# A change to a kernel

A Trainium2 kernel in raw Bass. Each change is traced through the code before it is run; then its result is given, and at the end why.

## The inputs

From the reference program:

~~~python
kernel_name = 'mk_adj_preln_d2_adj_64_abb032'
_drawn_inputs = setup_inputs
def setup_inputs(seed: int = 0):
    np.random.seed(seed)
    _w = jnp.asarray
    def _rec_inputs():
        import jax
        import jax.numpy as jnp
        _gk = jax.random.key(seed)
        x = -0.006082 + 1.001 * jax.random.normal(jax.random.fold_in(_gk, 1), (8192, 64), jnp.float32)
        _a = jax.random.bernoulli(jax.random.fold_in(_gk, 2), 0.000976562, (8192, 8192))
        _a = jnp.logical_or(_a, jnp.swapaxes(_a, -1, -2))
        _a = jnp.logical_or(_a, jnp.eye(8192, dtype=bool))
        adj = _a.astype(jnp.int32)
        return x, adj
    x, adj = _rec_inputs()
    def _L0_gnn_setup():
        import jax, jax.numpy as jnp
        import numpy as np
        ALPHA = 0.2
        NEG_INF = -9000000000000000.0
        key = jax.random.key(seed)
        k1, k2, k3, k4 = jax.random.split(key, 4)
        N, F_IN, F_OUT = (1024, 64, 64)
        h = jax.random.normal(k1, (N, F_IN), dtype=jnp.float32)
        adj = jax.random.randint(k2, (N, N), 0, 2, dtype=jnp.int32)
        lim_W = 1.414 * np.sqrt(6.0 / (F_IN + F_OUT))
        W = jax.random.uniform(k3, (F_IN, F_OUT), minval=-lim_W, maxval=lim_W, dtype=jnp.float32)
        lim_a = 1.414 * np.sqrt(6.0 / (2 * F_OUT + 1))
        a = jax.random.uniform(k4, (2 * F_OUT, 1), minval=-lim_a, maxval=lim_a, dtype=jnp.float32)
        return {'h': h, 'adj': adj, 'W': W, 'a': a}
    _L0_gnn_all = _L0_gnn_setup()
    _L0_gnn_in = {k: v for k, v in _L0_gnn_all.items() if k in ('W', 'a', )}
    del _L0_gnn_all
    def _L1_gnn_setup():
        import jax, jax.numpy as jnp
        import numpy as np
        N = 8192
        F_IN = 64
        F_OUT = 64
        ALPHA = 0.2
        NEG_INF = -9000000000000000.0
        key = jax.random.key(seed)
        k1, k2, k3, k4 = jax.random.split(key, 4)
        h = jax.random.normal(k1, (N, F_IN), dtype=jnp.float32)
        adj = jax.random.randint(k2, (N, N), 0, 2, dtype=jnp.int32)
        W = jax.random.normal(k3, (F_OUT, F_IN), dtype=jnp.float32) * (1.0 / np.sqrt(F_IN))
        a = jax.random.normal(k4, (2 * F_OUT,), dtype=jnp.float32) * (1.0 / np.sqrt(2 * F_OUT))
        return {'h': h, 'adj': adj, 'W': W, 'a': a}
    _L1_gnn_all = _L1_gnn_setup()
    _L1_gnn_in = {k: v for k, v in _L1_gnn_all.items() if k in ('W', 'a', )}
    del _L1_gnn_all
    return {
        "x": x,
        "adj": adj,
        "L0_gnn_W": _L0_gnn_in["W"],
        "L0_gnn_a": _L0_gnn_in["a"],
        "L1_gnn_W": _L1_gnn_in["W"],
        "L1_gnn_a": _L1_gnn_in["a"],
    }
def setup_inputs(seed=0):
    import zlib
    import numpy as np
    out = dict(_drawn_inputs(seed))
    spreads = {}
    factors = {}
    for name, (base, spread) in spreads.items():
        noise = np.random.default_rng([zlib.crc32(name.encode()), seed]).standard_normal(out[name].shape)
        drawn = base * np.exp(spread * noise) if base else spread * noise
        out[name] = jnp.asarray(drawn.astype(out[name].dtype))
    for name, factor in factors.items():
        out[name] = (out[name] * factor).astype(out[name].dtype)
    return out
~~~

## The kernel

This version passes the check below. Parts that the changes do not touch are left out, as marked.

~~~python
from contextlib import ExitStack
import numpy as np
import concourse.bass as bass
from concourse import mybir
ALU = mybir.AluOpType
ACT = mybir.ActivationFunctionType
AX = mybir.AxisListType
F32 = mybir.dt.float32
BF16 = mybir.dt.bfloat16
FP16 = mybir.dt.float16
FP8 = mybir.dt.float8e4
I32 = mybir.dt.int32
U16 = mybir.dt.uint16
U8 = mybir.dt.uint8
P = 128
LEAK = 0.2
EPS = 1e-5
BITS = 16
MARK = 0x40
MARKS = 0x4040
STEEP = 1e20
SPREAD = 12.0
# ... lines 23 to 28 stand in the diff
    GT = 4
    GROUP = GT * P
    GROUPS = N // GROUP
    GTS = (4, 8)
    LGROUPS = tuple(TILES // gt for gt in GTS)
    CTS = (8, 4)
    CHUNKS = tuple(TILES // ct for ct in CTS)
    UTS = (32, 16)
    UNPACKED = 2
    CPU = 4
    BLOCK = CTS[0] * GTS[0] * P
    LAYER = (0, LGROUPS[0] * CHUNKS[0])
    WPT = P // BITS
    LW = 1024
    LT = LW // P
    STEPS = N // LW
    GSTEPS = GT * STEPS
    PACE = GSTEPS // CHUNKS[0]
    AHEAD = 6 * PACE
# ... lines 48 to 50 left out
    H = F + 1
    PARTS = 2
    PIECE = PARTS * H
    COLS = (0, PIECE, 2 * PIECE, 3 * PIECE)
    TOP = 2.0 ** 14
    QT = TILES // 4
# ... lines 57 to 59 left out
    TOG = 4
# ... lines 61 to 65 left out
    FINISH = 6
# ... lines 67 to 71 left out
    def words_at(c, limit):
        done = [s + 1 for s in range(AHEAD + (c - 2) * PACE, AHEAD + (c - 1) * PACE) if (s + 1) % STEPS == 0]
# ... lines 74 to 91 left out
    def chunk(L, g, c):
        return g * CHUNKS[L] + (LAYER[L] + c)
    def where(L, r, e, side):
        if L == 0:
            return r, e
        q = 2 * r + e
        early = q < 3 * OWN_BANKS
        return q // 3 + (6 if early and side else 0), q % 3
    def last_in_bank(L, r, side):
        bank = where(L, r, 1, side)[0]
        return max(k for k in range(GTS[L]) if bank in (where(L, k, 0, side)[0], where(L, k, 1, side)[0]))
    with ExitStack() as ctx:
        def sb(name, shape, dt):
            return ctx.enter_context(nc.sbuf_tensor(name, shape, dt))
        def sem(name):
            return ctx.enter_context(nc.semaphore(name))
        x1 = nc.dram_tensor("x1_scratch", (N, F), F32)
# ... lines 109 to 111 left out
        psum = ctx.enter_context(nc.psum_tensor("psum", [P, 8, 512], F32))
# ... lines 113 to 138 left out
        wrow = sb("wrow", [F, 2, F], F32)
        wcol = sb("wcol", [F, 2, F], F32)
        acol = sb("acol", [F, 2, 2], F32)
        waug = sb("waug", [P, 2, 2, F + 2], F32)
        ones = sb("ones", [P, P], F32)
        mean = sb("mean", [P, TILES], F32)
        var = sb("var", [P, TILES], F32)
        std = sb("std", [P, TILES], F32)
        rstd = sb("rstd", [P, TILES], F32)
        sd = sb("sd", [P, TILES, 2], F32)
# ... lines 149 to 157 stand in the diff
        minus_d = sb("minus_d", [P, TILES], F32)
        bits = [work.rearrange("p (s j i) -> p s j i", s=UNPACKED, j=ut) for ut in UTS]
        tog = [toggle.rearrange("p (s j i) -> p s j i", s=TOG, j=ct) for ct in CTS]
        stage_f = stream.rearrange("p s w -> p (s w)").bitcast(F32)
        big = GTS[1]
# ... lines 163 to 172 left out
        sums_of = (sums0, sums1)
        total_of = (total0, total1)
        x_tiles = (x_tile0, x_tile1)
        y_tiles = (y_tile0, y_tile1)
        hneg_of = (hneg0, hneg1)
        th_of = (th0, th1)
        ex_of = (ex0, ex1)
        tmp_of = (tmp0, tmp1)
        rden_of = (rden0, rden1)
# ... lines 182 to 185 left out
        wh = work_f[:, 0:TILES * F].rearrange("p (t f) -> p t f", t=TILES)
# ... lines 187 to 199 left out
        LC = 8
        vlow = toggle[:, :].bitcast(F32).rearrange("p (c j) -> p c j", j=LW)
        vhigh = work_f[:, TILES * F:2 * TILES * F].rearrange("p (c j) -> p c j", j=LW)
        scores = [vlow[:, c, :] if c < LC // 2 else vhigh[:, c - LC // 2, :] for c in range(LC)]
        nat = natural.rearrange("p s w -> p (s w)").bitcast(U8)
        adj_chunk = nat[:, 0:4 * LW].bitcast(I32)
        masked_d = nat[:, 0:4 * LW].bitcast(F32)
        d_row = nat[:, 4 * LW:8 * LW].bitcast(F32)
        leaked = d_row
# ... lines 209 to 211 left out
        chunk_max = small[:, 2 * P:2 * P + LC]
        chunk_sum = small[:, 2 * P + LC:2 * P + 2 * LC]
        col = [small[:, 3 * P + k:3 * P + k + 1] for k in range(6)]
        s_cur, row_max, row_leak, minus_max, row_sum, row_inv = col
# ... lines 216 to 219 left out
        const_dve = sem("const_dve")
# ... lines 221 to 232 left out
        wh_mm = sem("wh_mm")
        s_turn = sem("s_turn")
        s_copied = sem("s_copied")
# ... lines 236 to 242 stand in the diff
        exp_ready = sem("exp_ready")
        whmean_mm = sem("whmean_mm")
        seed_step = sem("seed_step")
# ... lines 246 to 256 left out
        chunk_used = sem("chunk_used")
# ... lines 258 to 260 left out
        bank_done = sem("bank_done")
        bank_free = sem("bank_free")
        sums_free = sem("sums_free")
        neg_ready = sem("neg_ready")
        tanh_ready = sem("tanh_ready")
        finish_step = sem("finish_step")
# ... lines 267 to 272 stand in the diff
        gen_d_turn = pair("gen_d_turn")
        gen_d_copied = pair("gen_d_copied")
        gen_d_stored = pair("gen_d_stored")
        gen_x_in = pair("gen_x_in")
        gen_in = pair("gen_in")
        gen_masked = pair("gen_masked")
        gen_scores = pair("gen_scores")
        gen_probs = pair("gen_probs")
# ... lines 281 to 283 left out
        gen_neg = pair("gen_neg")
        gen_tanh = pair("gen_tanh")
        gen_y = pair("gen_y")
# ... lines 287 to 292 stand in the diff
            with eng.If(flag_value > 0):
                body()
        def settled(eng):
            eng.sem_inc(apart, 1)
        adj_t = adj.rearrange("(r p) (l w) -> r p l w", p=P, w=LW)
        block = ctx.enter_context(nc.Block())
        src_of = [x, x1[:, :]]
        dst_of = [x1[:, :], out]
        @block.sync
        def _(sp):
            sp.dma_start(wrow[:, 0, :], w0).then_inc(const_in, 16)
            sp.dma_start(wrow[:, 1, :], w1).then_inc(const_in, 16)
# ... lines 305 to 315 left out
            def move(L, g):
                gg = g + L * LGROUPS[0]
                gt = GTS[L]
                src = src_of[L].rearrange("(t p) f -> p t f", p=P)
                dst = dst_of[L].rearrange("(t p) f -> p t f", p=P)
                if not (isinstance(g, int) and gg == 0):
                    sp.wait_ge(finish_step, gg * FINISH)
                settled(sp)
                sp.dma_start(x_tiles[L][:, :, :], src[:, bass.ds(g * gt, gt), :]).then_inc(xt_in, 16)
                sp.wait_ge(y_ready, gg + 1)
                settled(sp)
                sp.dma_start(dst[:, bass.ds(g * gt, gt), :], y_tiles[L][:, :, :]).then_inc(y_stored, 16)
                sp.wait_ge(y_stored, (gg + 1) * 16)
                settled(sp)
            def load_row(L, g):
                gg = g + L * LGROUPS[0]
                rows = GTS[L] * P
# ... lines 333 to 335 left out
                sp.dma_start(into[:, g % 2, :] if isinstance(g, int) else into[:, bass.ds(g % 2, 1), :].rearrange("p o i -> p (o i)"),
                             s_dram[L:L + 1, bass.ds(g * rows, rows)].to_broadcast((P, rows))).then_inc(row_in, 16)
            def general(L):
# ... lines 339 to 341 left out
                with sp.Fori(0, TILES) as r:
                    sp.dma_start(x_gen, src_of[L].rearrange("(t p) f -> t p f", p=P)[bass.ds(r, 1)]
                                 .rearrange("t p f -> (t p) f")).then_inc(gen_x_in[L], 16)
                    for c in range(LC):
                        sp.wait_ge(gen_masked[L], r * LC + (c + 1))
                        settled(sp)
                        sp.dma_start(adj_chunk, adj_t[bass.ds(r, 1), :, c, :].rearrange("r p w -> (r p) w")
                                     ).then_inc(gen_in[L], 16)
                        sp.dma_start(d_row, d_dram[L:L + 1, c * LW:(c + 1) * LW].to_broadcast((P, LW))
                                     ).then_inc(gen_in[L], 16)
# ... lines 352 to 357 left out
            def replace(L, q0, q1, nth):
                rows = slice(q0 * QT * P, q1 * QT * P)
                sp.dma_start(dst_of[L][rows, :], y_general[L][rows, :]).then_inc(gen_fixed[L], 16)
                sp.wait_ge(gen_fixed[L], 16 * nth)
            load_x(0, 0, 4)
            sp.wait_ge(const_dve, 4)
# ... lines 364 to 368 left out
            with sp.Fori(2, GROUPS) as g:
                sp.wait_ge(masks_ready, (g - 1) * CHUNKS[0])
# ... lines 371 to 373 left out
            sp.wait_ge(conv, GROUPS * GSTEPS + STAGES)
# ... lines 375 to 384 left out
            with sp.Fori(2, LGROUPS[1]) as g:
                sp.wait_ge(masks_ready, (g - 1) * CHUNKS[1] + LAYER[1])
                settled(sp)
# ... lines 388 to 394 stand in the diff
            act.sem_inc(stored, 2)
            act.sem_inc(bank_free, GT)
            def store_words(g, k):
                r = g * GT + k
                act.wait_ge(packed, (r + 1) * STEPS + NAT)
                settled(act)
                nc.scalar.copy(words[:, :, bass.ds(r * WPT, WPT)],
                               psum[:, 4 + k % 2, 0:TILES * WPT].rearrange("p (t w) -> p t w", t=TILES)
# ... lines 403 to 409 left out
            def root(L, span):
# ... lines 411 to 413 left out
                nc.scalar.activation(std[:, t], var[:, t], ACT.Sqrt).then_inc(std_ready, 1)
            def rectify(L, b0, b1):
                for b in range(b0, b1):
                    act.wait_ge(turned, L * GROUPS + b + 1)
# ... lines 418 to 421 left out
            def prepare(L):
                act.wait_ge(s_turn, L + 1)
                nc.scalar.copy(s_turned, psum[0:TILES, TURN[L], 0:P]).then_inc(s_copied, 1)
# ... lines 425 to 428 left out
                nc.scalar.activation(uv[:, 1, :], zc[:, 3, :], ACT.Exp).then_inc(exp_ready, 1)
# ... lines 430 to 464 left out
            def signs(L, g, c):
# ... lines 466 to 470 left out
                for j in range(CTS[L] - own_tiles(L, g, c)):
                    t = c * CTS[L] + j
                    ins = nc.scalar.activation(tog[L][:, c % TOG, j, :], row, ACT.Relu,
                                               scale=STEEP, bias=steep_d[:, t:t + 1])
                ins.then_inc(sign_ready, 1)
            def take_sums(L, g, side):
                gt = GTS[L]
                act.wait_ge(sums_free, g + (L * LGROUPS[0] + 1))
                for r in range(gt):
                    last = last_in_bank(L, r, side)
                    if last < gt - 1:
                        act.wait_ge(bank_done, g * (gt - 1) + (L * LGROUPS[0] * (GTS[0] - 1) + last + 1))
                    else:
                        act.wait_ge(chunk_used, chunk(L, g, CHUNKS[L] - 1) + (TOG + 1))
                    settled(act)
                    for e in range(2):
                        bank, third = where(L, r, e, side)
                        ins = nc.scalar.activation(sums_of[L][:, r, PARTS * e:PARTS * (e + 1), :].rearrange("p k h -> p (k h)"),
                                                   psum[:, bank, COLS[third]:COLS[third + 1]], ACT.Copy,
                                                   scale=uv[:, e, bass.ds(g * GTS[L] + r, 1)])
                    ins.then_inc(bank_free, 1)
            def tanh(L, g):
                act.wait_ge(neg_ready, g + (L * LGROUPS[0] + 1))
                settled(act)
                nc.scalar.activation(th_of[L][:, :, :], hneg_of[L][:, :, :], ACT.Tanh, scale=0.5)
                nc.scalar.activation(ex_of[L][:, :, :], hneg_of[L][:, :, :], ACT.Exp).then_inc(tanh_ready, 1)
            def group(L, g, limit, first, side=0):
                act.wait_ge(row_in, (g + (L * LGROUPS[0] + 1)) * 16)
                for c in range(CHUNKS[L]):
# ... lines 500 to 503 left out
                    if not first:
                        if L == 0 and c == 1:
                            take_sums(0, g - 1, 0)
                        if L == 0 and c == 5:
                            tanh(0, g - 1)
                        if L == 1 and c == 2:
                            take_sums(1, g - 1, 1 - side)
                        if L == 1 and c == 13:
                            tanh(1, g - 1)
            act.wait_ge(const_dve, 2)
# ... lines 514 to 519 stand in the diff
            with act.Fori(1, GROUPS - 2) as g:
                group(0, g, ALL, False)
            group(0, GROUPS - 2, GSTEPS, False)
            group(0, GROUPS - 1, 0, False)
            take_sums(0, GROUPS - 1, 0)
            square_of(1, 0)
            square_of(1, 1)
            tanh(0, GROUPS - 1)
# ... lines 528 to 533 left out
            rectify(1, EARLY * QB, GROUPS)
            prepare(1)
            group(1, 0, 0, True)
            with act.Fori(0, LGROUPS[1] // 2 - 1) as h:
# ... lines 538 to 545 stand in the diff
            pool.wait_ge(const_pool, 1)
            nc.gpsimd.affine_select(out=ident[:, :], in_=ident[:, :], compare_op=ALU.not_equal, fill=1.0, base=0,
                                    pattern=[[-1, P]], channel_multiplier=1).then_inc(const_pool, 1)
            def load_adj(row_tile, first_step, steps=range(STEPS)):
                for s in steps:
                    slot = s % STAGES
                    pool.wait_ge(conv, first_step + (s + 1))
                    pool.dma_start(stage[:, slot, :], adj_t[bass.ds(row_tile, 1), :, s, :].rearrange("r p w -> (r p) w")
                                 ).then_inc(stage_in[slot], 16)
            def reduce_tops(L):
                pool.wait_ge(dmax_part, L + 1)
                nc.gpsimd.partition_all_reduce(top[:, :], tops[:, :], P,
                                               bass.bass_isa.ReduceOp.max).then_inc(dmax_ready, 1)
# ... lines 559 to 568 left out
        def _(dve):
            dve.sem_inc(conv, STAGES)
            dve.sem_inc(wh_free, 2)
            dve.sem_inc(parts_ready[0], 2)
            dve.sem_inc(parts_ready[1], 2)
            dve.sem_inc(sums_free, 1)
            links = [0]
            def link(ins):
                links[0] += 1
                ins.then_inc(chain, 1)
                dve.wait_ge(chain, links[0])
            def constants():
# ... lines 581 to 584 left out
                nc.vector.memset(seed_w[:, :], 0.0).then_inc(const_dve, 1)
# ... lines 586 to 592 left out
                link(nc.vector.tensor_reduce(packing_sum, hot.rearrange("p (b w e) -> p w b e", b=8, w=WPT), AX.XY,
                                             ALU.add))
                nc.vector.tensor_copy(pack_w[:, :], packing_sum).then_inc(const_dve, 1)
                dve.wait_ge(const_pe, 1)
                nc.vector.tensor_copy(wcol[:, :, :], psum[0:F, 0, 0:2 * F].rearrange("p (l f) -> p l f", l=2)
                                      ).then_inc(const_dve, 1)
                dve.wait_ge(const_pe, 2)
# ... lines 600 to 605 stand in the diff
                nc.vector.tensor_scalar(natural[:, s % NAT, :], stage[:, s % STAGES, :], 0.0, None,
                                        ALU.is_gt).then_inc(conv, 1)
            def centre(L, q):
                t = slice(q * QT, (q + 1) * QT)
                dve.wait_ge(x_in[q], 16 * (L + 1))
                link(nc.vector.tensor_reduce(mean[:, t], xall[L][:, t, :], AX.X, ALU.add))
                link(nc.vector.tensor_scalar(mean[:, t], mean[:, t], -1.0 / F, None, ALU.mult))
                nc.vector.tensor_tensor(xall[L][:, t, :], xall[L][:, t, :],
                                        mean[:, t].unsqueeze(2).to_broadcast((P, QT, F)),
                                        ALU.add).then_inc(centred, 1)
            def spread_of(L, q):
                t = slice(q * QT, (q + 1) * QT)
                dve.wait_ge(squared, 4 * L + q + 1)
                nc.vector.tensor_reduce(var[:, t], square[L][q], AX.X, ALU.add).then_inc(var_sums, 1)
            def variance(L, span):
# ... lines 621 to 623 left out
                nc.vector.tensor_scalar(var[:, t], var[:, t], 1.0 / F, EPS, ALU.mult, ALU.add).then_inc(var_ready, 1)
# ... lines 625 to 633 left out
            def take_wh(L, i):
                for k in range(QB):
# ... lines 636 to 638 left out
                    dve.wait_ge(wh_mm, b + (L * GROUPS + 1))
                    got = psum[:, PROJ[L] + k % 2, 0:GT * (F + 2)].rearrange("p (t f) -> p t f", t=GT)
                    t = bass.ds(b * GT, GT)
                    nc.vector.tensor_tensor(wh[:, t, :], got[:, :, 0:F],
                                            rstd[:, t].unsqueeze(2).to_broadcast((P, GT, F)), ALU.mult)
# ... lines 644 to 672 stand in the diff
                link(nc.vector.tensor_scalar(zc[:, 1, :], zc[:, 0, :], LEAK, None, ALU.mult))
                link(nc.vector.tensor_tensor(newton[:, :], zc[:, 0, :], zc[:, 1, :], ALU.max))
                nc.vector.tensor_tensor(zc[:, 2, :], zc[:, 0, :], newton[:, :], ALU.subtract)
# ... lines 676 to 678 left out
                nc.vector.tensor_scalar(uv[:, :, :], uv[:, :, :], shift[:, 3:4], None, ALU.mult)
                link(nc.vector.tensor_scalar(dg[:, :, :], dg[:, :, :], shift[:, 2:3], None, ALU.mult))
                dve.sem_inc(factors, 1)
# ... lines 682 to 686 left out
                def split(i):
                    for e in range(2):
                        dve.wait_ge(parts_ready[e], i * 2 + (L * SPLITS + 2))
                    for k in range(2):
                        t = bass.ds((i * 2 + k) * SB, SB)
                        for e in range(2):
                            nc.vector.tensor_tensor(rest[:, e, k, :, :], wh[:, t, :],
                                                    dg[:, e, t].unsqueeze(2).to_broadcast((P, SB, F)),
                                                    ALU.mult).then_inc(scaled[e], 1)
# ... lines 696 to 710 left out
            def plant(L, n):
                if n == 0:
                    dve.wait_ge(whmean_mm, L + 1)
                    nc.vector.tensor_reduce(seed[:, 0:F], psum[:, PROJ[L] + 1, 0:8 * F].rearrange("p (t f) -> p f t", t=8),
                                            AX.X, ALU.add).then_inc(seed_step, 1)
                else:
                    dve.wait_ge(seed_step, L * 8 + n)
                if n == 1:
                    nc.vector.tensor_scalar(seed[:, 0:F], seed[:, 0:F], SEED / N, None, ALU.mult).then_inc(seed_step, 1)
# ... lines 720 to 723 left out
                if n in (5, 7):
                    ins = nc.vector.scalar_tensor_tensor(seed_sum[:, :], seed_part[:, :], ident[:, n // 2 - 1:n // 2],
                                                         seed_sum[:, :], ALU.mult, ALU.add)
# ... lines 727 to 729 left out
                    nc.vector.tensor_tensor(seed[:, :], seed[:, :], seed_part[:, :], ALU.subtract).then_inc(seed_step, 1)
                if n == 8:
                    for k in range(3):
# ... lines 733 to 770 stand in the diff
                    link(nc.vector.tensor_scalar(y_gen, psum[:, 2, 0:F], row_inv, None, ALU.mult))
                    nc.vector.tensor_scalar(hneg0[:, 0, :], y_gen, 0.0, None, ALU.min).then_inc(gen_neg[L], 1)
                    dve.wait_ge(gen_tanh[L], r + 1)
                    link(nc.vector.tensor_scalar(hneg0[:, 0, :], th0[:, 0, :], -0.5, 0.5, ALU.mult, ALU.add))
                    link(nc.vector.reciprocal(hneg0[:, 0, :], hneg0[:, 0, :]))
                    link(nc.vector.tensor_tensor(hneg0[:, 0, :], hneg0[:, 0, :], th0[:, 0, :], ALU.mult))
# ... lines 777 to 780 left out
                    dve.sem_inc(gen_y[L], 1)
                    assert done[0] == GEN_STEPS, done[0]
            def unpack(L, g, u):
                n = chunk(L, g, (u - 1) * CPU)
                if not (isinstance(g, int) and n <= 0):
                    dve.wait_ge(chunk_used, n + TOG)
                gt, ut = GTS[L], UTS[L]
                half = CPU * BLOCK
# ... lines 789 to 798 left out
            def own_signs(L, g, c):
                dve.wait_ge(chunk_used, chunk(L, g, c) + 1)
                dve.wait_ge(row_in, (g + (L * LGROUPS[0] + 1)) * 16)
# ... lines 802 to 808 left out
            def masks(L, g, c, between):
# ... lines 810 to 819 left out
                if c % CPU == 0:
                    dve.wait_ge(unpacked, g * (CHUNKS[L] // CPU) + ((LAYER[L] + c) // CPU + 1))
# ... lines 822 to 828 left out
            def finish(L, g, step):
                gg = g + L * LGROUPS[0]
                gt = GTS[L]
                before = gg * FINISH
                parts4, sum1, inv, h, hn = sums_of[L], total_of[L], rden_of[L], tmp_of[L], hneg_of[L]
                if step == 0:
                    dve.wait_ge(bank_free, g * gt + (L * TILES + gt + GT))
                    nc.vector.tensor_tensor(parts4[:, :, 0:2, :], parts4[:, :, 0:2, :], parts4[:, :, 2:4, :],
                                            ALU.add).then_inc(finish_step, 1)
                if step == 1:
                    dve.wait_ge(finish_step, before + 1)
                    nc.vector.tensor_tensor(sum1[:, :, :], parts4[:, :, 0, :], parts4[:, :, 1, :],
                                            ALU.add).then_inc(finish_step, 1)
                if step == 2:
                    dve.wait_ge(finish_step, before + 2)
                    dve.sem_inc(sums_free, 1)
                    nc.vector.reciprocal(inv[:, :, :], sum1[:, :, F:H]).then_inc(finish_step, 1)
                if step == 3:
                    dve.wait_ge(finish_step, before + 3)
                    nc.vector.tensor_tensor(h[:, :, :], sum1[:, :, 0:F], inv[:, :, :].to_broadcast((P, gt, F)),
                                            ALU.mult).then_inc(finish_step, 1)
                if step == 4:
                    dve.wait_ge(finish_step, before + 4)
                    nc.vector.tensor_scalar(hn[:, :, :], h[:, :, :], 0.0, None, ALU.min).then_inc(neg_ready, 1)
                if step == 5:
                    dve.wait_ge(tanh_ready, gg + 1)
                    nc.vector.scalar_tensor_tensor(hn[:, :, :], ex_of[L][:, :, :], 1.0, th_of[L][:, :, :], ALU.add,
                                                   ALU.mult).then_inc(finish_step, 1)
                if step == 6:
                    dve.wait_ge(xt_in, (gg + 1) * 16)
                    nc.vector.scalar_tensor_tensor(h[:, :, :], h[:, :, :], 0.0, x_tiles[L][:, :, :], ALU.max,
                                                   ALU.add).then_inc(finish_step, 1)
                if step == 7:
                    dve.wait_ge(finish_step, before + FINISH)
# ... lines 863 to 868 stand in the diff
                        finish(0, g, k)
                    if c == 4 and k < 2:
                        finish(0, g, 3 + k)
                    if c == 6 and k > 0:
                        finish(0, g, 4 + k)
                    if c == 7 and k == 0:
                        finish(0, g, 7)
# ... lines 876 to 884 left out
            def group(L, g, limit, first):
                if L == 0:
                    dve.wait_ge(stored, g * GT + (GT + 2))
                for c in range(CHUNKS[L]):
# ... lines 889 to 893 left out
                                convert((g + 1) * (GSTEPS // 8), s)
                        if not first:
                            finish_between(L, g - 1, c, k)
# ... lines 897 to 902 stand in the diff
            spread_of(0, 1)
            centre(0, 3)
            spread_of(0, 2)
# ... lines 906 to 935 left out
            invert_std(1, 1)
            take_wh(1, EARLY)
            prepare(1)
# ... lines 939 to 946 stand in the diff
            pe.sem_inc(chunk_used, TOG)
            def constants():
                pe.wait_ge(const_in, 96)
                pe.wait_ge(const_pool, 2)
                for l in range(2):
                    ins = nc.tensor.transpose(psum[0:F, 0, l * F:(l + 1) * F], wrow[:, l, :], ident[0:F, 0:F])
                ins.then_inc(const_pe, 1)
                pe.wait_ge(const_dve, 3)
# ... lines 955 to 961 stand in the diff
                k = s // STEPS
                pe.wait_ge(conv, step + (STAGES + 1))
                if s % STEPS == 0:
                    pe.wait_ge(stored, g * GT + k + 1)
                settled(pe)
# ... lines 967 to 972 left out
            def prepare(L):
# ... lines 974 to 981 left out
                def project(b):
                    pe.wait_ge(ht_ready, L * GROUPS + b + 1)
                    pe.wait_ge(wh_free, L * GROUPS + b + 1)
# ... lines 985 to 1004 left out
                pe.wait_ge(wh_free, 2 + (L + 1) * GROUPS)
                nc.tensor.transpose(psum[0:TILES, TURN[L], 0:P], sd[:, :, 0], ident[:, :]).then_inc(s_turn, 1)
# ... lines 1007 to 1036 left out
            def seed_bank(L, g, r, side):
                for e in range(2):
                    bank, third = where(L, r, e, side)
                    if third == 0:
                        last = last_in_bank(L, r, side)
# ... lines 1042 to 1050 left out
            def group(L, g, limit, side=0):
                for c in range(CHUNKS[L]):
# ... lines 1053 to 1058 left out
                    for r in range(GTS[L]):
                        if c == 0:
                            seed_bank(L, g, r, side)
                        for j in range(CTS[L]):
                            t = c * CTS[L] + j
                            for e, mask in ((0, tog[L][:, c % TOG, j, r * P:(r + 1) * P]),
                                            (1, bits[L][:, (c // CPU) % UNPACKED, (c % CPU) * CTS[L] + j, r * P:(r + 1) * P])):
                                bank, third = where(L, r, e, side)
# ... lines 1067 to 1094 left out
def kernel(**inputs):
# ... lines 1096 to 1100 left out
    for name in _INS:
        a = np.ascontiguousarray(inputs[name])
        arrays[f"in_{name}_dram"] = a
        args.append(nc.dram_tensor(f"in_{name}_dram", a.shape, _mybir.dt.from_np(a.dtype), kind="ExternalInput").ap())
    args.append(nc.dram_tensor("out_dram", inputs["x"].shape, _mybir.dt.float32, kind="ExternalOutput").ap())
# ... lines 1106 to 1108 left out
~~~

## The check

Each version is built for the chip and then run in the instruction-level simulator with its race detector on. The run must end, and the outputs must be finite and agree with the reference within bounds. A version can fail by a data race, a semaphore race, a deadlock, NaN or inf, wrong values, a read of memory that it has not written, or a refusal by the build. The simulator fills memory that was never written with NaN and refuses most reads of bytes that still belong to an earlier tile.

## Change 1, to the kernel above

~~~diff
--- before.py
+++ after.py
@@ -23,6 +23,7 @@
 TALL = 16.0
 SEED = 2.0 ** -80
 FAR = 1e30
+ABOVE = 1.0001
 def gat2_kernel(nc, x, adj, w0, a0, w1, a1, out):
     N, F = x.shape
     TILES = N // P
@@ -149,9 +150,11 @@
         dg = sb("dg", [P, 2, TILES], F32)
         uv = sb("uv", [P, 2, TILES], F32)
         steep_d = sb("steep_d", [P, TILES], F32)
-        tops = sb("tops", [P, 3], F32)
-        top = sb("top", [P, 3], F32)
-        block_top = sb("block_top", [P, GROUPS], F32)
+        tops = sb("tops", [P, 2], F32)
+        top = sb("top", [P, 2], F32)
+        wsq = sb("wsq", [F, 2, F], F32)
+        wnorm = sb("wnorm", [P, 2], F32)
+        tall = sb("tall", [P, 2], F32)
         beyond = sb("beyond", [P, 2], F32)
         unsafe = sb("unsafe", [P, 2], I32)
         shift = sb("shift", [P, 4], F32)
@@ -236,7 +239,10 @@
         s_stored = sem("s_stored")
         factors = sem("factors")
         wh_free = sem("wh_free")
-        tops_found = sem("tops_found")
+        wsq_ready = sem("wsq_ready")
+        wnorm_mm = sem("wnorm_mm")
+        wnorm_ready = sem("wnorm_ready")
+        tall_ready = sem("tall_ready")
         dmax_part = sem("dmax_part")
         dmax_ready = sem("dmax_ready")
         exp_in = sem("exp_in")
@@ -267,6 +273,12 @@
         y_ready = sem("y_ready")
         xt_in = sem("xt_in")
         y_stored = sem("y_stored")
+        tail_act = sem("tail_act")
+        tail_dve = sem("tail_dve")
+        tail_step = sem("tail_step")
+        tail_neg = sem("tail_neg")
+        tail_tanh = sem("tail_tanh")
+        tail_y = sem("tail_y")
         def pair(name):
             return [sem(f"{name}_{l}") for l in range(2)]
         unsafe_ready = sem("unsafe_ready")
@@ -287,6 +299,20 @@
         gen_y_stored = pair("gen_y_stored")
         gen_fixed = pair("gen_fixed")
         gen_step = pair("gen_step")
+        LAST = LGROUPS[1] - 1
+        TAIL = GTS[1] // 2
+        TAIL_ACT = [q for q in range(2 * GTS[1]) if q // 3 % 2 == 0]
+        TAIL_DVE = [q for q in range(2 * GTS[1]) if q // 3 % 2 == 1]
+        def tail_sums(q):
+            return sums_of[1][:, q // 2, PARTS * (q % 2):PARTS * (q % 2 + 1), :].rearrange("p k h -> p (k h)")
+        def tail_factor(q):
+            return uv[:, q % 2, LAST * GTS[1] + q // 2:LAST * GTS[1] + q // 2 + 1]
+        def tail_row_done(eng, r):
+            last = last_in_bank(1, r, 1)
+            if last < GTS[1] - 1:
+                eng.wait_ge(bank_done, LAST * (GTS[1] - 1) + (LGROUPS[0] * (GTS[0] - 1) + last + 1))
+            else:
+                eng.wait_ge(chunk_used, chunk(1, LAST, CHUNKS[1] - 1) + (TOG + 1))
         def when_unsafe(eng, L, body):
             eng.wait_ge(unsafe_ready, L + 1)
             flag_value = eng.value_load(unsafe[0:1, L:L + 1], min_val=0, max_val=2)
@@ -388,7 +414,15 @@
                 load_row(1, g)
                 move(1, g - 2)
             move(1, LGROUPS[1] - 2)
-            move(1, LGROUPS[1] - 1)
+            sp.wait_ge(finish_step, (LGROUPS[0] + LAST) * FINISH)
+            sp.dma_start(x_tiles[1][:, :, :], src_of[1].rearrange("(t p) f -> p t f", p=P)[:, LAST * GTS[1]:TILES, :]
+                         ).then_inc(xt_in, 16)
+            for h in range(2):
+                t0 = LAST * GTS[1] + h * TAIL
+                sp.wait_ge(tail_y, h + 1)
+                sp.dma_start(dst_of[1].rearrange("(t p) f -> p t f", p=P)[:, t0:t0 + TAIL, :],
+                             y_tiles[1][:, h * TAIL:(h + 1) * TAIL, :]).then_inc(y_stored, 16)
+            sp.wait_ge(y_stored, (LGROUPS[0] + LAST + 2) * 16)
             when_unsafe(sp, 1, lambda: replace(1, 0, 4, 1))
         @block.scalar
         def _(act):
@@ -514,6 +548,8 @@
             for q in range(4):
                 square_of(0, q)
             root(0, 0)
+            act.wait_ge(wnorm_ready, 1)
+            nc.scalar.activation(tall[:, :], wnorm[:, :], ACT.Sqrt, scale=ABOVE * F).then_inc(tall_ready, 1)
             rectify(0, 0, GROUPS)
             prepare(0)
             group(0, 0, ALL, True)
@@ -538,8 +574,17 @@
                 group(1, h * 2 + 1, 0, False, 1)
                 group(1, h * 2 + 2, 0, False, 0)
             group(1, LGROUPS[1] - 1, 0, False, 1)
-            take_sums(1, LGROUPS[1] - 1, 1)
-            tanh(1, LGROUPS[1] - 1)
+            act.wait_ge(sums_free, LAST + (LGROUPS[0] + 1))
+            for q in TAIL_ACT:
+                tail_row_done(act, q // 2)
+                bank, third = where(1, q // 2, q % 2, 1)
+                nc.scalar.activation(tail_sums(q), psum[:, bank, COLS[third]:COLS[third + 1]], ACT.Copy,
+                                     scale=tail_factor(q)).then_inc(tail_act, 1)
+            for h in range(2):
+                rows = slice(h * TAIL, (h + 1) * TAIL)
+                act.wait_ge(tail_neg, h + 1)
+                nc.scalar.activation(th_of[1][:, rows, :], hneg_of[1][:, rows, :], ACT.Tanh, scale=0.5)
+                nc.scalar.activation(ex_of[1][:, rows, :], hneg_of[1][:, rows, :], ACT.Exp).then_inc(tail_tanh, 1)
         @block.gpsimd
         def _(pool):
             nc.gpsimd.memset(ident[:, :], 0.0).then_inc(const_pool, 1)
@@ -600,6 +645,8 @@
                 nc.vector.tensor_copy(waug[0:F, :, 0, F:F + 2], psum[0:F, 1, 0:4].rearrange("p (l k) -> p l k", l=2))
                 nc.vector.tensor_copy(waug[0:F, 0, 0, 0:F], wrow[:, 0, :])
                 nc.vector.tensor_copy(waug[0:F, 1, 0, 0:F], wcol[:, 1, :]).then_inc(const_dve, 1)
+                nc.vector.tensor_tensor(wsq[:, 0, :], wrow[:, 0, :], wrow[:, 0, :], ALU.mult)
+                nc.vector.tensor_tensor(wsq[:, 1, :], wcol[:, 1, :], wcol[:, 1, :], ALU.mult).then_inc(wsq_ready, 1)
             def convert(eights, s):
                 dve.wait_ge(stage_in[s % STAGES], (eights + (s // STAGES + 1)) * 16)
                 dve.wait_ge(packed, eights * 8 + (s + 1))
@@ -644,29 +691,25 @@
                     nc.vector.tensor_tensor(sd[:, t, :], got[:, :, F:F + 2],
                                             rstd[:, t].unsqueeze(2).to_broadcast((P, GT, 2)),
                                             ALU.mult).then_inc(wh_free, 1)
-                    dve.wait_ge(wh_free, b + (L * GROUPS + 3))
-                    ins = nc.vector.tensor_reduce(block_top[:, bass.ds(b, 1)], wh[:, t, :], AX.XY, ALU.max,
-                                                  apply_absolute_value=True)
-                ins.then_inc(tops_found, 1)
             def prepare(L):
                 dve.wait_ge(wh_free, 2 + (L + 1) * GROUPS)
-                dve.wait_ge(tops_found, (L + 1) * 4)
                 link(nc.vector.tensor_scalar(minus_d[:, :], sd[:, :, 1], -1.0, None, ALU.mult))
                 nc.vector.tensor_reduce(tops[:, 0:1], sd[:, :, 1], AX.X, ALU.max)
-                nc.vector.tensor_reduce(tops[:, 2:3], minus_d[:, :], AX.X, ALU.max)
-                nc.vector.tensor_reduce(tops[:, 1:2], block_top[:, :], AX.X, ALU.max).then_inc(dmax_part, 1)
+                nc.vector.tensor_reduce(tops[:, 1:2], minus_d[:, :], AX.X, ALU.max).then_inc(dmax_part, 1)
                 if L == 0:
                     for s in range(20, 28):
                         convert(0, s)
                 nc.vector.tensor_scalar(steep_d[:, :], sd[:, :, 1], STEEP, None, ALU.mult)
+                if L == 0:
+                    dve.wait_ge(tall_ready, 1)
                 dve.wait_ge(dmax_ready, L + 1)
                 nc.vector.tensor_scalar(shift[:, 0:1], top[:, 0:1], -1.0, None, ALU.mult)
                 nc.vector.tensor_scalar(shift[:, 1:2], top[:, 0:1], -LEAK, None, ALU.mult)
-                link(nc.vector.tensor_scalar(shift[:, 3:4], top[:, 1:2], 1.0, 1.0 / TOP, ALU.max, ALU.mult))
+                link(nc.vector.tensor_scalar(shift[:, 3:4], tall[:, L:L + 1], 1.0, 1.0 / TOP, ALU.max, ALU.mult))
                 nc.vector.reciprocal(shift[:, 2:3], shift[:, 3:4])
-                link(nc.vector.tensor_tensor(beyond[:, 0:1], top[:, 0:1], top[:, 2:3], ALU.add))
+                link(nc.vector.tensor_tensor(beyond[:, 0:1], top[:, 0:1], top[:, 1:2], ALU.add))
                 nc.vector.tensor_scalar(beyond[:, 0:1], beyond[:, 0:1], SPREAD, None, ALU.is_gt)
-                link(nc.vector.tensor_scalar(beyond[:, 1:2], top[:, 1:2], TALL, None, ALU.is_gt))
+                link(nc.vector.tensor_scalar(beyond[:, 1:2], tall[:, L:L + 1], TALL, None, ALU.is_gt))
                 nc.vector.tensor_tensor(unsafe[:, L:L + 1], beyond[:, 0:1], beyond[:, 1:2], ALU.add
                                         ).then_inc(unsafe_ready, 1)
                 link(nc.vector.tensor_scalar(zc[:, 0, :], sd[:, :, 0], top[:, 0:1], None, ALU.add))
@@ -733,38 +776,53 @@
                         ins = nc.vector.tensor_copy(seed_w[:, COLS[k]:COLS[k] + H], seed_sum[:, :])
                     ins.then_inc(seed_ready, 1)
                     nc.vector.memset(seed[:, F:H], SEED)
-            GEN_STEPS = 5 * LC + 6 + 3 * LC + 3 + 7
+            GEN_STEPS = 5 * LC + 6 + 3 * LC + LC + 2 + 7
+            HALF = LC // 2
             def general(L):
                 dve.sem_inc(gen_masked[L], 1)
                 with dve.Fori(0, TILES) as r:
                     done = [0]
-                    def link(ins):
+                    def link(ins, rolled=0):
                         done[0] += 1
                         ins.then_inc(gen_step[L], 1)
-                        dve.wait_ge(gen_step[L], r * GEN_STEPS + done[0])
-                    for c in range(LC):
-                        dve.wait_ge(gen_in[L], r * (LC * 32) + (c + 1) * 32)
-                        link(nc.vector.tensor_scalar(scores[c], adj_chunk, 0, None, ALU.is_gt))
-                        link(nc.vector.tensor_tensor(masked_d, scores[c], d_row, ALU.mult))
-                        link(nc.vector.tensor_scalar(scores[c], scores[c], FAR, -FAR, ALU.mult, ALU.add))
-                        link(nc.vector.tensor_tensor(scores[c], scores[c], masked_d, ALU.add))
-                        dve.sem_inc(gen_masked[L], 1)
-                        link(nc.vector.tensor_reduce(chunk_max[:, c:c + 1], scores[c], AX.X, ALU.max))
+                        dve.wait_ge(gen_step[L], rolled + (r * GEN_STEPS + done[0]))
+                    def quarter_of(region, c):
+                        return region[:, bass.ds(c, 1), :].rearrange("p o j -> p (o j)")
+                    for half, region in enumerate((vlow, vhigh)):
+                        settled(dve)
+                        with dve.Fori(0, HALF) as c:
+                            score = quarter_of(region, c)
+                            dve.wait_ge(gen_in[L], r * (LC * 32) + (c * 32 + (half * HALF + 1) * 32))
+                            link(nc.vector.tensor_scalar(score, adj_chunk, 0, None, ALU.is_gt), c * 5)
+                            link(nc.vector.tensor_tensor(masked_d, score, d_row, ALU.mult), c * 5)
+                            link(nc.vector.tensor_scalar(score, score, FAR, -FAR, ALU.mult, ALU.add), c * 5)
+                            link(nc.vector.tensor_tensor(score, score, masked_d, ALU.add), c * 5)
+                            dve.sem_inc(gen_masked[L], 1)
+                            link(nc.vector.tensor_reduce(chunk_max[:, bass.ds(c + half * HALF, 1)], score, AX.X, ALU.max),
+                                 c * 5)
+                        done[0] += 5 * (HALF - 1)
                     link(nc.vector.tensor_copy(s_cur, sd[:, bass.ds(r, 1), 0]))
                     link(nc.vector.tensor_reduce(row_max, chunk_max, AX.X, ALU.max))
                     link(nc.vector.tensor_tensor(row_max, row_max, s_cur, ALU.add))
                     link(nc.vector.tensor_scalar(row_leak, row_max, LEAK, None, ALU.mult))
                     link(nc.vector.tensor_tensor(row_max, row_max, row_leak, ALU.max))
                     link(nc.vector.tensor_scalar(minus_max, row_max, -1.0, None, ALU.mult))
-                    for c in range(LC):
-                        link(nc.vector.tensor_scalar(scores[c], scores[c], s_cur, None, ALU.add))
-                        link(nc.vector.tensor_scalar(leaked, scores[c], LEAK, None, ALU.mult))
-                        link(nc.vector.tensor_tensor(scores[c], scores[c], leaked, ALU.max))
-                        dve.sem_inc(gen_scores[L], 1)
-                    for c in range(LC):
-                        dve.wait_ge(gen_probs[L], r * LC + (c + 1))
-                        ins = nc.vector.tensor_reduce(chunk_sum[:, c:c + 1], scores[c], AX.X, ALU.add)
-                    link(ins)
+                    for half, region in enumerate((vlow, vhigh)):
+                        settled(dve)
+                        with dve.Fori(0, HALF) as c:
+                            score = quarter_of(region, c)
+                            link(nc.vector.tensor_scalar(score, score, s_cur, None, ALU.add), c * 3)
+                            link(nc.vector.tensor_scalar(leaked, score, LEAK, None, ALU.mult), c * 3)
+                            link(nc.vector.tensor_tensor(score, score, leaked, ALU.max), c * 3)
+                            dve.sem_inc(gen_scores[L], 1)
+                        done[0] += 3 * (HALF - 1)
+                    for half, region in enumerate((vlow, vhigh)):
+                        settled(dve)
+                        with dve.Fori(0, HALF) as c:
+                            dve.wait_ge(gen_probs[L], r * LC + (c + half * HALF + 1))
+                            link(nc.vector.tensor_reduce(chunk_sum[:, bass.ds(c + half * HALF, 1)], quarter_of(region, c),
+                                                         AX.X, ALU.add), c)
+                        done[0] += HALF - 1
                     link(nc.vector.tensor_reduce(row_sum, chunk_sum, AX.X, ALU.add))
                     link(nc.vector.reciprocal(row_inv, row_sum))
                     dve.wait_ge(gen_mm[L], (r + 1) * LC + 1)
@@ -863,6 +921,50 @@
                     if not (isinstance(g, int) and gg == 0):
                         dve.wait_ge(y_stored, gg * 16)
                     nc.vector.tensor_tensor(y_tiles[L][:, :, :], hn[:, :, :], h[:, :, :], ALU.add).then_inc(y_ready, 1)
+            tail_order = []
+            def tail_rows(h):
+                for q in TAIL_DVE:
+                    if q // GTS[1] == h:
+                        tail_row_done(dve, q // 2)
+                        bank, third = where(1, q // 2, q % 2, 1)
+                        nc.vector.tensor_scalar(tail_sums(q), psum[:, bank, COLS[third]:COLS[third + 1]], tail_factor(q), None,
+                                                ALU.mult).then_inc(tail_dve, 1)
+            def tail(h, step):
+                rows = slice(h * TAIL, (h + 1) * TAIL)
+                parts4, sum1, inv, ht1, hn = (sums_of[1][:, rows], total_of[1][:, rows], rden_of[1][:, rows], tmp_of[1][:, rows],
+                                              hneg_of[1][:, rows])
+                def counts(ins):
+                    tail_order.append((h, step))
+                    ins.then_inc(tail_step, 1)
+                def wait_step(k):
+                    dve.wait_ge(tail_step, tail_order.index((h, k)) + 1)
+                if step == 0:
+                    dve.wait_ge(tail_act, sum(q // GTS[1] <= h for q in TAIL_ACT))
+                    dve.wait_ge(tail_dve, sum(q // GTS[1] <= h for q in TAIL_DVE))
+                    counts(nc.vector.tensor_tensor(parts4[:, :, 0:2, :], parts4[:, :, 0:2, :], parts4[:, :, 2:4, :], ALU.add))
+                if step == 1:
+                    wait_step(0)
+                    counts(nc.vector.tensor_tensor(sum1, parts4[:, :, 0, :], parts4[:, :, 1, :], ALU.add))
+                if step == 2:
+                    wait_step(1)
+                    counts(nc.vector.reciprocal(inv, sum1[:, :, F:H]))
+                if step == 3:
+                    wait_step(2)
+                    counts(nc.vector.tensor_tensor(ht1, sum1[:, :, 0:F], inv.to_broadcast((P, TAIL, F)), ALU.mult))
+                if step == 4:
+                    wait_step(3)
+                    nc.vector.tensor_scalar(hn, ht1, 0.0, None, ALU.min).then_inc(tail_neg, 1)
+                if step == 5:
+                    dve.wait_ge(xt_in, (LGROUPS[0] + LGROUPS[1]) * 16)
+                    counts(nc.vector.scalar_tensor_tensor(ht1, ht1, 0.0, x_tiles[1][:, rows, :], ALU.max, ALU.add))
+                if step == 6:
+                    dve.wait_ge(tail_tanh, h + 1)
+                    counts(nc.vector.scalar_tensor_tensor(hn, ex_of[1][:, rows, :], 1.0, th_of[1][:, rows, :], ALU.add,
+                                                          ALU.mult))
+                if step == 7:
+                    wait_step(6)
+                    dve.wait_ge(y_stored, (LGROUPS[0] + LAST) * 16)
+                    nc.vector.tensor_tensor(y_tiles[1][:, rows, :], hn, ht1, ALU.add).then_inc(tail_y, 1)
             def finish_between(L, g, c, k):
                 if L == 0:
                     if c == 3:
@@ -897,6 +999,9 @@
                     masks(L, g, c, between)
             constants()
             centre(0, 0)
+            dve.wait_ge(wnorm_mm, 1)
+            nc.vector.tensor_reduce(wnorm[:, :], psum[:, 6, 0:2 * F].rearrange("p (l f) -> p l f", l=2), AX.X, ALU.max
+                                    ).then_inc(wnorm_ready, 1)
             centre(0, 1)
             spread_of(0, 0)
             centre(0, 2)
@@ -939,8 +1044,19 @@
             group(1, 0, 0, True)
             with dve.Fori(1, LGROUPS[1]) as g:
                 group(1, g, 0, False)
-            for step in (0, 1, 2, 3, 4, 6, 5, 7):
-                finish(1, LGROUPS[1] - 1, step)
+            dve.wait_ge(sums_free, LAST + (LGROUPS[0] + 1))
+            tail_rows(0)
+            for step in range(2):
+                tail(0, step)
+            tail_rows(1)
+            for step in range(2, 5):
+                tail(0, step)
+                tail(1, step - 2)
+            for step in range(5, 8):
+                tail(1, step - 2)
+                tail(0, step)
+            for step in range(6, 8):
+                tail(1, step)
         @block.tensor
         def _(pe):
             pe.sem_inc(packed, NAT)
@@ -955,7 +1071,9 @@
                 nc.tensor.matmul(psum[0:F, 1, 0:2], wcol[:, 0, :], acol[:, 0, :], start=True, stop=True)
                 nc.tensor.matmul(psum[0:F, 1, 2:4], wrow[:, 1, :], acol[:, 1, :], start=True, stop=True
                                  ).then_inc(const_pe, 1)
-                pe.wait_ge(const_dve, 4)
+                pe.wait_ge(wsq_ready, 1)
+                nc.tensor.matmul(psum[:, 6, 0:2 * F], ones[0:F, :], wsq[:, :, :].rearrange("p l f -> p (l f)"),
+                                 start=True, stop=True).then_inc(wnorm_mm, 1)
                 pe.wait_ge(waug_twice, 16)
             def pack(g, s):
                 step = g * GSTEPS + s
~~~

### Trace

1. The diff, hunk by hunk.
- `ABOVE` added.
- `tops`, `top` shrink to 2 columns; `block_top` removed; new `wsq` [F,2,F], `wnorm`, `tall`.
- `tops_found` removed; four weight-norm semaphores and six `tail_*` semaphores added.
- Helpers: LAST = 7, TAIL = 4, TAIL_ACT, TAIL_DVE, `tail_row_done`.
- SP: the last `move` is replaced by one x load and two half stores.
- ACT: Sqrt into `tall`; last `take_sums`/`tanh` replaced by tail copies from PSUM and two Tanh/Exp pairs.
- DVE: `wsq` products; `block_top` reduce and its `wh_free` wait removed; `prepare` reads `tall`.
- DVE `general`: rolled loops, GEN_STEPS changed.
- DVE `tail_rows`, `tail`; `wnorm` reduce from bank 6; new tail order.
- PE: `const_dve >= 4` wait replaced by `wsq_ready`; matmul into bank 6.

2. Constants. TILES = 64, LGROUPS = (16, 8), CHUNKS = (8, 16), LAYER[1] = 128, FINISH = 6.

3. Weight-norm chain. `wsq[:, 0]` reads `wrow`, a DMA result; DVE has passed `const_pe >= 1`, which follows PE's `const_in >= 96`. `wsq[:, 1]` reads `wcol`, written by a DVE copy carrying the third `const_dve` increment; PE waits `const_dve, 3` before the matmuls that raise `const_pe` to 2, and DVE waits `const_pe, 2`, so that read is ordered. PE waits `wsq_ready` on the later of the two products. That increment also follows the fourth `const_dve` increment in the strict FIFO DVE queue, so it covers the dropped wait on `const_dve, 4`. The writer of `ones` is in left-out lines. The matmul has K = 64, M = 128, N = 128 fp32, inside one bank.

4. Is bank 6 reused before DVE has read it? The reduce waits `wnorm_mm` and raises `wnorm_ready`; ACT waits it before `rectify(0, ...)`, and the projection waits `ht_ready`. Later PE work downstream of `rectify` is ordered after the read. PE transposes ahead of `rectify` are in left-out lines, so their banks cannot be named. No cycle forms: the matmul needs only DVE `constants()`, and the reduce comes after `constants()` and `centre(0, 0)`.

5. Values. `tall[L]` = sqrt(1.0001 · 64 · max column sum of squares) bounds |wh|, since a normalised row has norm at most 8. Layer 0: lim_W = 1.414·sqrt(6/128) = 0.306, mean square 0.031, column sum about 2, maximum near 2.6, tall near 13. Layer 1: column sum about 1, maximum near 1.5, tall near 10. Both lie under TALL = 16. The scale enters `dg` as its reciprocal and `uv` directly, so it cancels. `wsq` uses the same orientations as `waug`. DVE waits `tall_ready` at L = 0, and program order carries that to L = 1.

6. Removed block in `take_wh`. It takes away `wh_free >= b + 3` per block and `tops_found`. `prepare` still waits `wh_free, 2 + (L + 1) * GROUPS`, the last block's increment, before reading `sd` or `wh`. In `prepare`, `minus_d` is linked before its reduce; both columns of `tops` are written before `dmax_part`; `top[:, 1:2]` is now the maximum of −d, as `beyond` needs.

7. `general`. Links per row: 5 static + 15 per half gives 40; 6; 3 + 9 per half gives 24; 1 + 3 per half gives 8; 2; then the last 7. The old total 5·8+6+24+3+7 had one link for the sums plus two; the new has eight plus two, which is `LC + 2`. The assert holds. Rolled wait, half 1, c = 3, fifth link: 15 + done 25 = 40, the real count. `gen_in` for half 1, c = 3: 96 + 160 = 256 = 8·32, as before.

8. Tail banks. With side = 1, q = 2r + e goes to bank q // 3, plus 6 if early. TAIL_ACT = {0,1,2,6,7,8,12,13,14}, TAIL_DVE = {3,4,5,9,10,11,15}. The split follows the parity of q // 3, so each bank has one reader. OWN_BANKS is left out; q // 3 reaches 5, so an offset to banks 6 or 7 stays disjoint from the rest. Could PE still write a bank being read? `tail_row_done(eng, q // 2)` waits for `last_in_bank(1, r, 1)`, computed from the e = 1 bank. For q = 2 (bank 0), r = 1 has e = 1 at q = 3, last row 2, later than bank 0's last row 1. For q = 15, r = 7, the wait is on `chunk_used`. The numbers equal `take_sums(1, 7, 1)`: 49 + 48 + last + 1, and 112 + 128 + 15 + 5 = 260. The PSUM page's per-bank guard is met.

9. `sums_of[1]` overwrite. `sums_free` starts at 1 and gains one per finished group at step 2; 16 + 7 groups give 24 = LAST + 17. Both ACT and DVE wait 24, and that increment follows `finish_step >= before + 2`. The DVE `tensor_scalar` has one PSUM input, a pointer scalar from `uv` and an SBUF output, all legal.

10. `tail` step 0. h = 0 needs q < 8: ACT {0,1,2,6,7} = 5, DVE {3,4,5} = 3. h = 1: 9 and 7. Each semaphore has one incrementing engine in ascending q. The writes cover all 16 q.

11. Tail order. Emitted: (0,0), (0,1), rows 1, (0,2), (1,0), (0,3), (1,1), (0,4), (1,2), then (1,3), (0,5), (1,4), (0,6), (1,5), (0,7), (1,6), (1,7). Does half 1 miss a step? Step 5 of the third loop gives (1,3), 6 gives (1,4), 7 gives (1,5); the last loop gives 6 and 7, so all eight appear. Every `wait_step` index exists when asked. (0,5) rewrites `ht1` of half 0, read by (0,4); (1,3) waits on (1,2), which is issued after (0,4), and that wait covers the read; (0,5)'s own read of (0,3) is covered by the wait in (0,4). (1,5)'s own read of (1,3) is likewise covered by (1,4)'s wait on (1,3). Step 7 waits on step 6, counted after step 5 for both halves. Step 6 writes `hn` after `tail_tanh`, raised by the Exp that follows the Tanh.

12. Older group buffers. Group 22's step 7 reads `hn` and `h` on DVE earlier in the queue than the tail's `tail_dve` increments, and DVE's wait on `tail_dve` in step 0 covers it. ACT's writes to `th`, `ex` wait `tail_neg`, raised after DVE issued group 22's step 5. `xt_in` target (16 + 8)·16 = 384 is the 24th load. SP waits `finish_step, 23·6 = 138`, reached by group 22, before reloading `x_tiles[1]`.

13. `y_stored`. DVE waits 23·16 = 368, the store of group 22. For h = 1 the first half store may be in flight past 368, but 368 was already met. SP's final wait is 25·16 = 400, both stores in full; `replace` follows it. No deadlock: `move(1, 6)` needs only `y_ready` 23, raised inside the DVE loop.

14. Weighing. No printed line gives a certain fault. The riskiest new accesses are the split ACT/DVE reads of PSUM, closed by the parity split and `tail_row_done`, and the bank 6 reduce, closed by `act.wait_ge(wnorm_ready, 1)` for the work printed. Remaining doubt lies in left-out users of bank 6 and register use in the nested loops. The forecast is a pass.

Verdict before the run: it passes the check (chance of passing: 66 in 100).

### Result

The version passed the check. It also gave the right result on a Trainium2 chip.

## Why change 1 passed

A near version failed with a data race:

~~~text
PsumBankConflict: PSUM bank conflict (core 0): Activation READ(psum) and the earlier DVE READ(psum) both use PSUM bank 6, partitions 0-31, and nothing orders them: the earlier instruction is DVE instruction #2169 and engine Activation is only synchronized with DVE instructions through #2168.
[cut]
~~~

From that version to this one (the hunks that bear on the fault; 4 others are left out):

~~~diff
--- before.py
+++ after.py
@@ -302,4 +302,10 @@
         LAST = LGROUPS[1] - 1
         TAIL = GTS[1] // 2
+        TAIL_ACT = [q for q in range(2 * GTS[1]) if q // 3 % 2 == 0]
+        TAIL_DVE = [q for q in range(2 * GTS[1]) if q // 3 % 2 == 1]
+        def tail_sums(q):
+            return sums_of[1][:, q // 2, PARTS * (q % 2):PARTS * (q % 2 + 1), :].rearrange("p k h -> p (k h)")
+        def tail_factor(q):
+            return uv[:, q % 2, LAST * GTS[1] + q // 2:LAST * GTS[1] + q // 2 + 1]
         def tail_row_done(eng, r):
             last = last_in_bank(1, r, 1)
@@ -570,10 +576,9 @@
             group(1, LGROUPS[1] - 1, 0, False, 1)
             act.wait_ge(sums_free, LAST + (LGROUPS[0] + 1))
-            for r in range(GTS[1]):
-                tail_row_done(act, r)
-                bank, third = where(1, r, 0, 1)
-                nc.scalar.activation(sums_of[1][:, r, 0:PARTS, :].rearrange("p k h -> p (k h)"),
-                                     psum[:, bank, COLS[third]:COLS[third + 1]], ACT.Copy,
-                                     scale=uv[:, 0, LAST * GTS[1] + r:LAST * GTS[1] + r + 1]).then_inc(tail_act, 1)
+            for q in TAIL_ACT:
+                tail_row_done(act, q // 2)
+                bank, third = where(1, q // 2, q % 2, 1)
+                nc.scalar.activation(tail_sums(q), psum[:, bank, COLS[third]:COLS[third + 1]], ACT.Copy,
+                                     scale=tail_factor(q)).then_inc(tail_act, 1)
             for h in range(2):
                 rows = slice(h * TAIL, (h + 1) * TAIL)
@@ -916,11 +924,10 @@
             tail_order = []
             def tail_rows(h):
-                for r in range(h * TAIL, (h + 1) * TAIL):
-                    tail_row_done(dve, r)
-                    bank, third = where(1, r, 1, 1)
-                    nc.vector.tensor_scalar(sums_of[1][:, r, PARTS:2 * PARTS, :].rearrange("p k h -> p (k h)"),
-                                            psum[:, bank, COLS[third]:COLS[third + 1]],
-                                            uv[:, 1, LAST * GTS[1] + r:LAST * GTS[1] + r + 1], None, ALU.mult
-                                            ).then_inc(tail_dve, 1)
+                for q in TAIL_DVE:
+                    if q // GTS[1] == h:
+                        tail_row_done(dve, q // 2)
+                        bank, third = where(1, q // 2, q % 2, 1)
+                        nc.vector.tensor_scalar(tail_sums(q), psum[:, bank, COLS[third]:COLS[third + 1]], tail_factor(q), None,
+                                                ALU.mult).then_inc(tail_dve, 1)
             def tail(h, step):
                 rows = slice(h * TAIL, (h + 1) * TAIL)
~~~

The rule comes from the message and from the Trainium skill, "PSUM — Partial Sum Buffer", which agree: two engines on one bank × quadrant collide, read against read too. The page adds that disjoint columns do not help.

The weak place is the last group, where ACT and DVE both read PSUM and no semaphore orders their reads of the first half. `where` packs three pieces into a bank: `q = 2 * r + e`, bank `q // 3`, plus 6 if `early and side`.

The near version split by `e`: ACT read `where(1, r, 0, 1)`, DVE read `where(1, r, 1, 1)`. Pieces q = 0 and 2 went to ACT and q = 1 to DVE, all in one bank. With side = 1 that is bank 6 when those pieces are early (`OWN_BANKS` is not printed). The message names bank 6, so the pair is likely DVE's q = 1 against ACT's q = 0 or 2.

This version splits by bank: `TAIL_ACT` takes `q // 3 % 2 == 0` (9 pieces), `TAIL_DVE` takes `== 1` (7 pieces). The offset 6 is even, so parity survives and each bank has one reading engine. `take_sums` reads the same banks and has no such split, since ACT alone makes its reads. The near version on a chip: not run.

The trace in hindsight. Step 8 decided it: the parity of `q // 3` leaves each bank one reading engine; its counts 49 + 48 and 260 hold.

Step 8, "q = 2 (bank 0)": with side = 1 this early piece goes to bank 6, the bank the message names; last row 1 stands.

Step 13, "`move(1, 6)` needs only `y_ready` 23": it also waits `finish_step` 132 and `y_stored` 368.

Steps 3 (`ones`), 4 (users of bank 6), 8 (`OWN_BANKS`) and 13 (where `y_ready` 23 is raised) rested on left-out lines; step 5's maxima were estimates. The pass settles the bank 6 doubt and the register doubt for the build.

To carry over. When the evacuation of PSUM is split between ACT and DVE, map every piece to its bank and check that each bank × quadrant has one reading engine or a semaphore between the two; different columns of one bank do not separate them.
